# A change to a kernel

A Trainium2 kernel in raw Bass. Each change is traced through the code before it is run; then its result is given, and at the end why.

## The inputs

The reference program's inputs, by name, type and shape:

~~~text
x: float32 [4, 512, 256]
ctx_1024: float32 [4, 64, 256]
L0_attn_w_q: float32 [256, 256]
L0_attn_w_k: float32 [256, 256]
L0_attn_w_v: float32 [256, 256]
L0_attn_w_o: float32 [256, 256]
L0_xattn_wq: float32 [256, 256]
L0_xattn_bq: float32 [256]
L0_xattn_wk: float32 [256, 256]
L0_xattn_bk: float32 [256]
L0_xattn_wv: float32 [256, 256]
L0_xattn_bv: float32 [256]
L0_xattn_wo: float32 [256, 256]
L0_xattn_bo: float32 [256]
L0_ffn_router_w: float32 [8, 256]
L0_ffn_w1: float32 [8, 1024, 256]
L0_ffn_w2: float32 [8, 256, 1024]
~~~

## The kernel

This version passes the check below. Parts that the changes do not touch are left out, as marked.

~~~python
from contextlib import ExitStack
import concourse.bass as bass
from concourse import mybir
F32 = mybir.dt.float32
BF16 = mybir.dt.bfloat16
I32 = mybir.dt.int32
U32 = mybir.dt.uint32
ALU = mybir.AluOpType
ACT = mybir.ActivationFunctionType
AX = mybir.AxisListType
P = 128
NB, S, D = 4, 512, 256
H, HD = 16, 16
SC = 64
T = NB * S
NT = T // P
QT = S // P
KD = D // P
NE, FF = 8, 1024
KF = FF // P
HG = 4
NU = H // HG
# ... lines 23 to 30 stand in the diff
CAP = T // P
NSLOT = (2 * T) // P + NE - 1
# ... lines 33 to 38 stand in the diff
    KB = 1024
    BASE = 16512
    R_CONST = BASE
    R_Q = R_CONST + 11 * KB + 768
    R_K = R_Q + 64 * KB
    R_V = R_K + 64 * KB
    R_O = R_V + 16 * KB
    R_P = R_O + 32 * KB
    R_END = R_P + 20 * KB
    assert R_END <= nc.sbuf_usable_end, (R_END, nc.sbuf_usable_end)
    place = {}
    def sb(name, cols, dt, region, rows=P):
        width = cols * (2 if dt == BF16 else 4)
        at = place.get(region, region)
        place[region] = at + (width + 31) // 32 * 32
        return nc.alloc_sbuf_tensor_at(name, [rows, cols], dt, offset=at)
    def sem(name):
        return ctx.enter_context(nc.semaphore(name))
    def ds(start, n):
        return slice(start, start + n) if isinstance(start, int) else bass.ds(start, n)
    identf = sb("identf", P, F32, R_CONST)
    identb = sb("identb", P, BF16, R_CONST)
    onesrc = sb("onesrc", 512, BF16, R_CONST, 3)
    one = sb("one", 1, F32, R_CONST)
# ... lines 63 to 78 left out
    first = sb("first", QT, F32, R_CONST)
# ... lines 80 to 85 left out
    slot = [sb(f"slot{i}", 2 * QT, U32, R_CONST) for i in range(2)]
# ... lines 87 to 94 left out
    nmx = [sb(f"nmx{i}", HG * QT, F32, R_CONST) for i in range(2)]
    mres = [sb(f"mres{i}", HG * QT, F32, R_CONST) for i in range(2)]
    m3 = [sb(f"m3_{i}", M3W, BF16, R_CONST) for i in range(2)]
# ... lines 98 to 113 stand in the diff
    wn = D * KD
    place[R_V] = R_V
    xr = sb("xr", NT * D, F32, R_V)
    LATE = R_K + 32 * KB
    place[LATE] = LATE
# ... lines 119 to 129 left out
    bq4_s = sb("bq4_s", KD, F32, LATE)
    assert place[LATE] <= R_K + 48 * KB
    X_REG = R_K
# ... lines 133 to 143 stand in the diff
    mres2 = sb("mres2", H * QT, F32, X_REG)
    m32 = sb("m32", 3 * H * QT, BF16, X_REG)
    mT2 = sb("mT2", 2 * P, BF16, X_REG, 3 * 8 * QT)
    assert place[X_REG] <= LATE
    Y_REG = R_K + 48 * KB
    osb = [sb(f"osb{i}", D, F32, Y_REG) for i in range(2)]
    o2 = [sb(f"o2_{i}", D, F32, Y_REG) for i in range(2)]
    ybuf = [sb(f"ybuf{i}", D, F32, Y_REG) for i in range(QT)]
    xTs = sb("xTs", KD * S, F32, Y_REG)
    rec = [sb(f"rec{i}", H, F32, Y_REG) for i in range(2)]
    bst = [sb(f"bst{i}", 6, F32, Y_REG) for i in range(QT)]
# ... lines 155 to 160 stand in the diff
    wexp = sb("wexp", NE * EW, F32, R_Q)
    place[R_O] = R_O
    w1c = [sb(f"w1c{i}", KD * FF, F32, R_O) for i in range(2)]
    hidT = [sb(f"hidT{i}", FF, F32, R_O) for i in range(2)]
    xt = [sb(f"xt{i}", D, F32, R_O) for i in range(2)]
# ... lines 166 to 168 left out
    fst = [sb(f"fst{i}", 6, F32, R_O) for i in range(NT)]
    fmv = sb("fmv", 2 * NT, F32, R_O)
    fve = sb("fve", NT, F32, R_O)
    fnm = sb("fnm", NT, F32, R_O)
    frs = sb("frs", NT, F32, R_O)
# ... lines 174 to 180 stand in the diff
    acc = nc.dram_tensor("acc", [T, D], F32).ap()
    metas = nc.dram_tensor("metas", [(PAD_BLOCK + 1) * P, 2], F32).ap()
    s_w = [sem(f"w{n}_loaded") for n in "qkv"]
# ... lines 184 to 254 left out
    s_fn = sem("final_normed")
    s_fl = sem("final_normed_last")
    s_out = sem("output_stored")
# ... lines 258 to 274 stand in the diff
    s_e = sem("scores_ready")
    s_exp = sem("probs_ready")
    s_pv = sem("pv_done")
    s_oev = sem("o_ready")
    s_vu = sem("v_unit_ready")
    def bank(n, k=1):
        return ps[:, n:n + k, :].rearrange("p a b -> p (a b)")
    FILLED = 13
    LG_STEP, SEL_STEP, POS_STEP, RT = 2, 17, 18, 21
# ... lines 284 to 298 stand in the diff
            for r in range(3):
# ... lines 300 to 365 stand in the diff
        load_residual(3)
        sp.wait_ge(s_k2c[4], 1)
        sp.dma_start(scrk2.rearrange("(m p) r t -> p m (r t)", p=P),
                     k2parts[:, :].rearrange("p (m a) -> p m a", m=KD)).then_inc(s_k2st, 16)
        sp.wait_ge(s_k2st, 16)
        for g, r in enumerate(K_PART):
            sp.dma_start(k2st[HD * g:HD * g + HD, :].rearrange("d (h t) -> d h t", h=H),
                         scrk2[:, r].rearrange("(h d) t -> d h t", d=HD)).then_inc(s_k2, 16)
        for b in range(NB):
# ... lines 375 to 381 left out
            for g, r in enumerate(Q_PART):
                sp.dma_start(qst[HD * g:HD * g + HD, ds(b * H * S, H * S)].rearrange("d (h t) -> d h t", h=H),
                             scr2[ds(b, 1), :, r].rearrange("b (h d) t -> d (b h) t", d=HD)).then_inc(s_q2l, 16)
        def load_expert(e):
            if e > 0:
                sp.wait_ge(s_we, 16 * e)
            sp.dma_start(wexp[:, ds(e * EW, KF * D)].rearrange("p (k n) -> p k n", k=KF),
                         w2T[ds(e, 1)].rearrange("e (k p) n -> p (e k) n", p=P)).then_inc(s_we, 16)
# ... lines 390 to 432 left out
    def _(pool):
        pool.memset(identf[:, :], 0.0).then_inc(s_ident, 1)
        pool.memset(onesrc[:, :], 1.0).then_inc(s_const, 1)
        pool.memset(one[:, :], 1.0).then_inc(s_const, 1)
        pool.memset(ahead[:, 0:1], 0.0).then_inc(s_oev, 1)
        pool.memset(ahead[:, 1:2], 0.0).then_inc(s_oev2, 1)
        pool.memset(ahead[:, 2:3], 0.0).then_inc(s_mrow[1], 16)
        pool.wait_ge(s_ident, 1)
        pool.wait_ge(s_const, 2)
        pool.affine_select(out=identf[:, :], in_=identf[:, :], compare_op=ALU.not_equal, fill=1.0, base=0,
                           pattern=[[-1, P]], channel_multiplier=1).then_inc(s_ident, 1)
        pool.wait_ge(s_ident, 2)
# ... lines 445 to 450 stand in the diff
                v = v.unsqueeze(1)
            return pool.tensor_tensor(to, of, v.to_broadcast(list(of.shape)), ALU.mult)
# ... lines 453 to 479 stand in the diff
            pool.wait_ge(s_msplit, 3 * w + 2)
# ... lines 481 to 500 stand in the diff
            ins.then_inc(s_fill, 1)
        fill(pool.memset(halves[:, :], -0.5))
        fill(pool.memset(onesb[:, :], 1.0))
# ... lines 504 to 507 left out
        for m, op, pattern, cm in ((ltri, ALU.is_gt, [[1, P]], -1), (upto, ALU.is_ge, [[1, NE], [-1, NE]], 0)):
# ... lines 509 to 519 left out
        def split_q2(b):
            pool.wait_ge(s_q2c[2], b + 1)
            p_v = parts2[:, :].rearrange("p (m r t) -> p m r t", m=KD, r=3)
# ... lines 523 to 600 left out
        for b in range(NB):
            sl = slice(QT * b, QT * (b + 1))
            pool.wait_ge(s_fv, 2 * (b + 1))
            pool.tensor_tensor(frs[:, sl], fve[:, sl], halves[:, 0:QT], ALU.pow).then_inc(s_fr, 1)
            pool.wait_ge(s_fr, b + 1)
# ... lines 606 to 631 stand in the diff
            act.activation(o2[n % 2][:, :], ps[:, 2 + n % 2, 0:D], ACT.Copy).then_inc(s_o2[ph], 1)
        def copy_xT(ph, b, pair):
            act.wait_ge(s_tp3[ph], 2 * b + pair + 1)
            act.activation(xTs[:, :].rearrange("p (k t) -> p k t", k=KD)[:, :, 2 * P * pair:2 * P * (pair + 1)],
                           ps[:, 6, :].rearrange("p (k t) -> p k t", k=KD), ACT.Copy).then_inc(s_xTs[ph], 1)
        q_v = parts2[:, :].rearrange("p (m r t) -> p m r t", m=KD, r=3)
        q2t_v = q2t[:, :].rearrange("p (m t) -> p m t", m=KD)
        def q2_out(b, m):
            act.wait_ge(s_q2, 2 * b + m + 1)
            act.wait_ge(s_q2c[3], b)
            act.activation(q2t[:, m * S:(m + 1) * S], ps[:, 7 - m, :], ACT.Identity, bias=bq4_s[:, m:m + 1],
                           scale=SCALE).then_inc(s_q2t, 1)
        def q2_part1(b):
            act.wait_ge(s_q2t, 2 * b + 2)
            act.wait_ge(s_q2st, 16 * b)
            act.activation(q_v[:, :, 0, :], q2t_v, ACT.Copy).then_inc(s_q2c[0], 1)
        def q2_part2(b):
            act.wait_ge(s_q2c[1], b + 1)
            act.activation(q_v[:, :, 1, :], q2t_v, ACT.Copy).then_inc(s_q2c[2], 1)
# ... lines 651 to 702 left out
        def copy_xtT(t, j):
            act.wait_ge(s_tpx, t + 1)
            act.activation(xtT[j % 2][:, :], ps[:, 6, 0:D], ACT.Copy).then_inc(s_xtT, 1)
        def gelu(t, j):
# ... lines 707 to 709 left out
            act.activation(hidT[j % 2][:, :], bank(2 * (j % 2), 2), ACT.Gelu).then_inc(s_h, 1)
# ... lines 711 to 722 left out
        for n in range(NT - QT):
            act.wait_ge(s_fm, n // QT + 1)
            act.activation(xr[:, n * D:(n + 1) * D], xr[:, n * D:(n + 1) * D], ACT.Identity, bias=fmr[:, n:n + 1],
# ... lines 726 to 769 stand in the diff
            dve.tensor_tensor(v2all[:, :].rearrange("p (b n) -> p b n", b=NB),
                              bank(0, 2)[0:SC, :].rearrange("p (b n) -> p b n", b=NB),
                              bv_s[:, :].unsqueeze(1).to_broadcast([SC, NB, D]), ALU.add).then_inc(s_v2, 1)
            dve.tensor_scalar(bq4_s[:, :], bq_s[:, :], SCALE, None, ALU.mult).then_inc(s_bq4, 1)
        def context_k():
# ... lines 775 to 780 left out
            k_v = k2parts[:, :].rearrange("p (m r t) -> p m r t", m=KD, r=3)
            dve.tensor_copy(k_v[:, :, 0, :], k2t_v).then_inc(s_k2c[1], 1)
            dve.wait_ge(s_k2c[1], 1)
            dve.tensor_tensor(k2t_v, k2t_v, k_v[:, :, 0, :], ALU.subtract).then_inc(s_k2c[2], 1)
            dve.wait_ge(s_k2c[2], 1)
# ... lines 786 to 810 stand in the diff
            dve.reciprocal(rec[n % 2][:, :].unsqueeze(2), o_v[:, :, HD:HD + 1]).then_inc(s_rec[ph], 1)
            dve.wait_ge(s_rec[ph], n + 1)
            dve.tensor_tensor(osb[n % 2][:, :].rearrange("p (h d) -> p h d", d=HD), o_v[:, :, 0:HD],
                              rec[n % 2][:, :].unsqueeze(2).to_broadcast([P, H, HD]), ALU.mult).then_inc(s_on[ph], 1)
# ... lines 815 to 863 left out
        def max2_parts(b):
# ... lines 865 to 868 left out
            out3 = m32[:, :].rearrange("p (g r a) -> p g r a", g=2, r=3)
# ... lines 870 to 876 left out
        def max2_T(b, at=6):
# ... lines 878 to 997 left out
        def weigh(t):
# ... lines 999 to 1001 left out
            dve.tensor_scalar(yw[t % 2][:, :], ps[:, 4 + t % 2, 0:D], slot_meta(t, 1), None, ALU.mult).then_inc(s_yw, 1)
# ... lines 1003 to 1007 left out
        for b in range(NB):
# ... lines 1009 to 1019 left out
            dve.tensor_scalar(fnm[:, sl], mean, -1.0, None, ALU.mult).then_inc(s_fv, 1)
        dve.wait_ge(s_fm, NB)
        for n in range(NT - QT, NT):
            dve.tensor_scalar(xr[:, n * D:(n + 1) * D], xr[:, n * D:(n + 1) * D], frs[:, n:n + 1], fmr[:, n:n + 1],
# ... lines 1024 to 1124 stand in the diff
                                   ctx_s[:, k * NB * SC + b * SC:k * NB * SC + (b + 1) * SC],
                                   xwv_s[:, k * D:(k + 1) * D], start=(k == 0), stop=(k == KD - 1))
            mm.then_inc(s_c, 1)
        def context_k():
            for m in range(KD):
                for k in range(KD):
# ... lines 1131 to 1141 stand in the diff
                pe.wait_ge(s_on[ph], n - 1)
            for g in range(NU):
                mm = pe.transpose(ps[:, n % 2, g * P:(g + 1) * P],
                                  oT[:, (n // QT * NU + g) * S + n % QT * P:(n // QT * NU + g) * S + (n % QT + 1) * P],
                                  identf[:, :])
            mm.then_inc(s_tp1[ph], 1)
        def turn_back(ph, n):
# ... lines 1149 to 1151 left out
            for k in range(KD):
                mm = pe.transpose(ps[:, 2 + n % 2, k * P:(k + 1) * P], osb[n % 2][:, k * P:(k + 1) * P], identf[:, :])
            mm.then_inc(s_tp2[ph], 1)
        def out_proj(ph, n):
# ... lines 1156 to 1158 left out
            for k in range(KD):
                mm = pe.matmul(ps[:, 4 + n % 2, 0:D], o2[n % 2][:, k * P:(k + 1) * P],
                               (wo_s, xwo_s)[ph][:, k * D:(k + 1) * D], start=(k == 0), stop=(k == KD - 1))
            mm.then_inc(s_op[ph], 1)
        def turn_x(ph, b, pair):
# ... lines 1164 to 1166 left out
            for i in range(2):
                n = QT * b + 2 * pair + i
                for k in range(KD):
                    mm = pe.transpose(ps[:, 6, k * 2 * P + i * P:k * 2 * P + (i + 1) * P],
# ... lines 1171 to 1182 left out
        def q2_proj(b, m):
            pe.wait_ge(s_xTs[0], 2 * b + 2)
            pe.wait_ge(s_q2t, 2 * b)
            for k in range(KD):
                mm = pe.matmul(ps[:, 7 - m, :], xwq_s[:, k * D + m * P:k * D + (m + 1) * P],
# ... lines 1188 to 1195 left out
        def max2_tile(b, t):
            if not (isinstance(b, int) and b == 0 and t < 2):
                pe.wait_ge(s_m2f, QT * b + t - 1)
            slot = 2 * (t % 2)
            for h in range(H):
                mm = pe.matmul(ps[:, slot + h // 8, (h % 8) * SC:(h % 8 + 1) * SC],
# ... lines 1202 to 1204 left out
        def max2_turn(b, at=6):
            pe.wait_ge(s_m2p, b + 1)
            pe.wait_ge(s_m2c, b)
            for g in range(2):
                mm = pe.transpose(ps[:, at, :].bitcast(BF16)[0:3 * 8 * QT, g * P:(g + 1) * P],
# ... lines 1210 to 1216 left out
        def pv2(b, g):
            pe.wait_ge(s_exp2, H * b + HG * (g + 1))
            pe.wait_ge(s_oev2, NU * b + g + 1)
            for h in range(HG * g, HG * (g + 1)):
                mm = pe.matmul(ps[VW * (h % HG):VW * (h % HG + 1), 7, :], v2u[:, h * VW:(h + 1) * VW],
# ... lines 1222 to 1274 left out
        def logits(b, tiles):
# ... lines 1276 to 1278 left out
            for t in tiles:
                for k in range(KD):
                    mm = pe.matmul(ps[:, 7, t * NE:(t + 1) * NE], xTs[:, k * S + t * P:k * S + (t + 1) * P],
# ... lines 1282 to 1371 left out
    got = run_bass_kernel_spmd(nc, [arrays], core_ids=[0]).results[0]["out_rows"]
    return got.reshape(x.shape)
~~~

## The check

Each version is built for the chip and then run in the instruction-level simulator with its race detector on. The run must end, and the outputs must be finite and agree with the reference within bounds. A version can fail by a data race, a semaphore race, a deadlock, NaN or inf, wrong values, a read of memory that it has not written, or a refusal by the build. The simulator fills memory that was never written with NaN and refuses most reads of bytes that still belong to an earlier tile.

## Change 1, to the kernel above

~~~diff
--- before.py
+++ after.py
@@ -23,8 +23,10 @@
 VW = 32
 SCALE = HD ** -0.5
 EPS = 1e-5
-Q_PART = (0, 0, 1, 1, 0, 2)
-K_PART = (0, 1, 0, 1, 2, 0)
+Q_PART = (0, 1, 2, 0, 1, 0)
+K_PART = (0, 0, 0, 1, 1, 2)
+Q_RUNS = ((0, 3), (3, 2), (5, 1))
+STACK_LOADS = len(Q_RUNS) + len(K_PART)
 ROWS = HD * len(Q_PART)
 MROWS = ROWS + 3
 M3W = 96
@@ -33,6 +35,31 @@
 PAD_BLOCK = NE * CAP
 META_GROUPS = tuple((t, min(t + 4, NSLOT)) for t in range(0, NSLOT, 4))
 NO_TOKEN = 2 * T
+HB = H // 2
+NHB = 2 * NB
+NUN = NB * NU
+KBUF = 4
+MT = HG * (S // P)
+Q_IN = {1: 4, 3: 5, 5: 6, 7: 7}
+K_IN = {2: 4, 4: 5, 6: 6, 8: 7}
+V_IN = {3: (2, 0), 4: (2, 1), 5: (3, 0), 6: (3, 1)}
+QK_AT, V_AT, TURN_AT = 3, 11, 7
+def ring_order():
+    order = [("q", 0), ("k", 0), ("q", 1), ("k", 1), ("v", 0, 0), ("v", 0, 1), ("q", 2), ("k", 2),
+             ("v", 1, 0), ("v", 1, 1), ("q", 3), ("k", 3)]
+    for w in range(NUN):
+        for k in range(MT):
+            order.append(("max", w, k))
+            if k == QK_AT and w - 2 in Q_IN:
+                order.append(("q", Q_IN[w - 2]))
+            if k == QK_AT and w - 2 in K_IN:
+                order.append(("k", K_IN[w - 2]))
+            if k == V_AT and w - 2 in V_IN:
+                order.append(("v",) + V_IN[w - 2])
+            if k == TURN_AT and w > 0:
+                order.append(("turn", w - 1))
+    return order + [("turn", NUN - 1)]
+RING = {use: n for n, use in enumerate(ring_order())}
 def decoder_layer(nc, x, xT, ctxT, wqT, wkT, wvT, woT, xwq, xbq, xwk, xbk, xwv, xbv, xwo, xbo,
                   rwT, w1T, w2T, out):
     ctx = ExitStack()
@@ -98,16 +125,21 @@
     mT = [sb(f"mT{i}", P, BF16, R_CONST, 3 * HG * QT) for i in range(2)]
     assert place[R_CONST] <= R_Q
     qst = sb("qst", NB * H * S, BF16, R_Q, MROWS)
-    kst = sb("kst", NB * H * S, BF16, R_K, MROWS)
+    kst = sb("kst", KBUF * HB * S, BF16, R_K, MROWS)
     vall = sb("vall", NT * D, F32, R_V)
-    parts = [sb(f"parts{i}", KD * 3 * S, BF16, R_O) for i in range(2)]
-    tmp = [sb(f"tmp{i}", KD * S, F32, R_O) for i in range(2)]
-    wq_s = sb("wq_s", KD * D, F32, R_P)
-    wk_s = sb("wk_s", KD * D, F32, R_P)
-    wv_s = sb("wv_s", KD * D, F32, R_P)
-    xTb = [sb(f"xTb{b}", KD * S, F32, (R_O, R_P)[b % 2]) for b in range(NB)]
-    place[R_O] = R_O
-    place[R_P] = R_P
+    W_REG = R_K + 32 * KB
+    place[W_REG] = W_REG
+    parts = [[sb(f"parts{i}{n}", 3 * S, BF16, W_REG) for n in "qk"] for i in range(2)]
+    tmp = [[sb(f"tmp{i}{n}", S, F32, W_REG) for n in "qk"] for i in range(2)]
+    wq_s = sb("wq_s", KD * D, F32, W_REG)
+    wk_s = sb("wk_s", KD * D, F32, W_REG)
+    wv_s = sb("wv_s", KD * D, F32, W_REG)
+    wq_p = sb("wq_p", KD * D, F32, W_REG)
+    wk_p = sb("wk_p", KD * D, F32, W_REG)
+    assert place[W_REG] <= R_K + 64 * KB
+    place[R_Q] = R_Q + 48 * KB
+    xTb = [sb(f"xTb{b}", KD * S, F32, R_Q) for b in range(NB)]
+    assert place[R_Q] <= R_K
     oT = sb("oT", NB * NU * S, F32, R_O)
     probs = [sb(f"probs{i}", S, F32, R_P) for i in range(8)]
     vu = [sb(f"vu{i}", QT * HG * VW, F32, R_P) for i in range(2)]
@@ -133,11 +165,11 @@
     place[X_REG] = X_REG
     k2st = sb("k2st", H * NB * SC, BF16, X_REG, MROWS)
     v2all = sb("v2all", NB * D, F32, X_REG, SC)
+    k2t = sb("k2t", KD * NB * SC, F32, X_REG)
     v2u = sb("v2u", H * VW, F32, X_REG)
+    assert place[X_REG] <= R_K + 16 * KB
     q2t = sb("q2t", KD * S, F32, X_REG)
     parts2 = sb("parts2", KD * 3 * S, BF16, X_REG)
-    k2t = sb("k2t", KD * NB * SC, F32, X_REG)
-    k2parts = sb("k2parts", KD * 3 * NB * SC, BF16, X_REG)
     place[R_P] = R_P
     probs2 = [sb(f"probs2_{i}", S, F32, R_P) for i in range(8)]
     nmx2 = sb("nmx2", H * QT, F32, X_REG)
@@ -155,6 +187,7 @@
     mv = sb("mv", 2 * QT, F32, Y_REG)
     ve = sb("ve", QT, F32, Y_REG)
     rstd = sb("rstd", QT, F32, Y_REG)
+    k2parts = sb("k2parts", KD * 3 * NB * SC, BF16, Y_REG)
     assert place[Y_REG] <= R_K + 64 * KB
     EW = KF * D
     place[R_Q] = R_Q
@@ -174,7 +207,7 @@
     fmr = sb("fmr", NT, F32, R_O)
     assert place[R_O] <= R_P
     ps = ctx.enter_context(nc.psum_tensor("ps", [P, 8, 512], F32))
-    scr = [nc.dram_tensor(f"scr{n}", [NB, D, 3, S], BF16).ap() for n in "qk"]
+    scr = [nc.dram_tensor(f"scr{n}", [NHB, 3, P, S], BF16).ap() for n in "qk"]
     scr2 = nc.dram_tensor("scr_q2", [NB, D, 3, S], BF16).ap()
     scrk2 = nc.dram_tensor("scr_k2", [D, 3, NB * SC], BF16).ap()
     x2d = nc.dram_tensor("x2d", [T, D], F32).ap()
@@ -258,17 +291,15 @@
     s_xT = [sem(f"xT_loaded_{b}") for b in range(NB)]
     s_ident = sem("ident_ready")
     s_const = sem("const_ready")
-    s_proj = sem("proj_ready")
     s_p1 = sem("part1_ready")
-    s_r1 = sem("rest1_ready")
     s_p2 = sem("part2_ready")
-    s_p3 = sem("part3_ready")
-    s_vev = sem("v_ready")
-    s_st = [sem("q_parts_stored"), sem("k_parts_stored")]
-    s_stack = sem("stacks_loaded")
+    s_p3 = [sem(f"part3_ready_{n}") for n in range(2)]
+    s_st = [[sem(f"{n}_parts_stored_{i}") for n in "qk"] for i in range(2)]
+    s_stack = [sem(f"stacks_loaded_{n}") for n in range(2)]
     s_ones = sem("ones_rows_loaded")
-    s_mready = sem("max_scores_ready")
-    s_mfree = sem("max_scores_used")
+    s_turn = sem("weight_columns_sorted")
+    s_mready = sem("ring_ready")
+    s_mfree = sem("ring_used")
     s_msplit = sem("max_split_step")
     s_m3 = sem("max_parts_ready")
     s_mrow = [sem("max_rows_even_loaded"), sem("max_rows_odd_loaded")]
@@ -284,15 +315,14 @@
     def slot_meta(t, c):
         return mt[:, 2 * t + c:2 * t + c + 1]
     block = ctx.enter_context(nc.Block())
-    MT = HG * QT
-    def max_tile(w, k):
-        return k if isinstance(w, int) and w == 0 else (MT + 1) * w - 1 + k + k // 8
-    def max_turned(w, last=False):
-        return (MT + 1) * w + (MT if last else MT + 8)
-    def tile_slot(j, k, first=False):
-        return (k if first else (MT + 1) * j - 1 + k + k // 8) % 4
-    def proj_bank(b, which):
-        return 4 + 2 * ((3 * b + which) % 2)
+    def ready(*use):
+        return RING[use] + 1
+    def ring_bank(*use):
+        return RING[use] % 4
+    def q_cols(w, h):
+        return (w * HG + h) * S
+    def k_cols(w, h):
+        return (w * HG + h) % (KBUF * HB) * S
     def max2_rows(queue, b):
         queue.wait_ge(s_m2c, b + 1)
         for hh in range(2):
@@ -300,66 +330,92 @@
                 queue.dma_start(qst[ROWS + r:ROWS + r + 1, ds(b * H * S + hh * H * S // 2, H * S // 2)]
                              .rearrange("p (a t) -> p a t", t=P),
                              mT2[8 * QT * r:8 * QT * (r + 1), hh * P:(hh + 1) * P]).then_inc(s_m2l, 16)
-    def third_part(engine, b, qk):
-        p_v = parts[qk][:, :].rearrange("p (m r t) -> p m r t", m=KD, r=3)
-        engine.tensor_tensor(p_v[:, :, 2, :], tmp[qk][:, :].rearrange("p (m t) -> p m t", m=KD), p_v[:, :, 1, :],
-                             ALU.subtract).then_inc(s_p3, 1)
+    def third_part(engine, hb, qk):
+        part = parts[hb % 2][qk]
+        engine.tensor_tensor(part[:, 2 * S:3 * S], tmp[hb % 2][qk][:, :], part[:, S:2 * S],
+                             ALU.subtract).then_inc(s_p3[hb % 2], 1)
     @block.sync
     def _(sp):
         def load_x(b):
             sp.dma_start(xTb[b][:, :].rearrange("p (k n) -> p k n", k=KD),
                          xT.rearrange("(k p) n -> p k n", p=P)[:, :, b * S:(b + 1) * S]).then_inc(s_xT[b], 16)
-        for i, (w_s, w) in enumerate(((wq_s, wqT), (wk_s, wkT), (wv_s, wvT))):
+        def load_w(i, w_s, w):
             sp.dma_start(w_s[:, :].rearrange("p (k n) -> p k n", k=KD), w.rearrange("(k p) n -> p k n", p=P)).then_inc(s_w[i], 16)
-            if i == 0:
-                load_x(0)
-        for b in range(1, NB):
-            load_x(b)
+        load_x(0)
+        load_w(0, wq_s, wqT)
+        load_w(1, wk_s, wkT)
+        load_w(2, wv_s, wvT)
+        load_x(1)
         sp.wait_ge(s_const, 1)
         sp.dma_start(kst[ROWS:MROWS, :].rearrange("p (a b) -> p a b", b=512),
-                     onesrc[:, :].unsqueeze(1).to_broadcast([3, NB * H * S // 512, 512])).then_inc(s_ones, 16)
+                     onesrc[:, :].unsqueeze(1).to_broadcast([3, KBUF * HB * S // 512, 512])).then_inc(s_ones, 16)
+        def store_parts(hb):
+            for qk in range(2):
+                sp.wait_ge(s_p3[hb % 2], hb // 2 * 2 + qk + 1)
+                sp.dma_start(scr[qk][hb].rearrange("r p t -> p r t"),
+                             parts[hb % 2][qk][:, :].rearrange("p (r t) -> p r t", r=3)).then_inc(s_st[hb % 2][qk], 16)
+        def load_stacks(hb):
+            if hb >= KBUF:
+                sp.wait_ge(s_exp, HG * QT * 2 * (hb - KBUF + 1))
+            if hb == 6:
+                sp.wait_ge(s_mready, ready("v", 1, 1))
+            if hb == 7:
+                sp.wait_ge(s_mready, max(ready("v", 3, 1), ready("k", 7)))
+            if hb >= 2:
+                sp.wait_ge(s_stack[hb % 2], 16 * STACK_LOADS * (hb // 2))
+            at = hb * HB * S
+            sp.wait_ge(s_st[hb % 2][0], 16 * (hb // 2 + 1))
+            for g, n in Q_RUNS:
+                sp.dma_start(qst[HD * g:HD * (g + n), at:at + HB * S],
+                             scr[0][hb, 0:n].rearrange("r (d h) t -> (r d) (h t)", d=HD)).then_inc(s_stack[hb % 2], 16)
+            at = hb % KBUF * HB * S
+            sp.wait_ge(s_st[hb % 2][1], 16 * (hb // 2 + 1))
+            for g, r in enumerate(K_PART):
+                sp.dma_start(kst[HD * g:HD * (g + 1), at:at + HB * S],
+                             scr[1][hb, r].rearrange("(d h) t -> d (h t)", d=HD)).then_inc(s_stack[hb % 2], 16)
+        def max_rows(w):
+            sp.wait_ge(s_mfree, ready("turn", w))
+            for r in range(3):
+                sp.dma_start(qst[ROWS + r:ROWS + r + 1, q_cols(w, 0):q_cols(w + 1, 0)].rearrange("p (a t) -> p a t", t=P),
+                             mT[w % 2][HG * QT * r:HG * QT * (r + 1), :]).then_inc(s_mrow[w % 2], 16)
+        store_parts(0)
+        load_stacks(0)
+        store_parts(1)
+        load_stacks(1)
+        load_x(2)
+        load_x(3)
+        store_parts(2)
         sp.wait_ge(s_pad, 1)
         sp.dma_start(metas.rearrange("(p a) c -> p (a c)", p=P), pad_meta[:, :]).then_inc(s_padded, 16)
-        def make_stacks(b):
-            for qk in range(2):
-                sp.wait_ge(s_p3, 2 * b + qk + 1)
-                sp.dma_start(scr[qk][ds(b, 1)].rearrange("b (m p) r t -> p (b m) (r t)", p=P),
-                             parts[qk][:, :].rearrange("p (m a) -> p m a", m=KD)).then_inc(s_st[qk], 16)
-            sp.wait_ge(s_stack, 192 * b)
-            for qk, stack, part in ((0, qst, Q_PART), (1, kst, K_PART)):
-                sp.wait_ge(s_st[qk], 16 * (b + 1))
-                for g, r in enumerate(part):
-                    sp.dma_start(stack[HD * g:HD * g + HD, ds(b * H * S, H * S)].rearrange("d (h t) -> d h t", h=H),
-                                 scr[qk][ds(b, 1), :, r].rearrange("b (h d) t -> d (b h) t", d=HD)).then_inc(s_stack, 16)
-        def max_rows(w, j, last=False):
-            sp.wait_ge(s_mfree, max_turned(w, last) + 1)
-            for r in range(3):
-                sp.dma_start(qst[ROWS + r:ROWS + r + 1, ds(w * HG * S, HG * S)].rearrange("p (a t) -> p a t", t=P),
-                             mT[j % 2][HG * QT * r:HG * QT * (r + 1), :]).then_inc(s_mrow[j % 2], 16)
-        for b in range(NB - 1):
-            make_stacks(b)
-        max_rows(0, 0)
-        make_stacks(NB - 1)
-        with sp.Fori(0, NB - 1) as b:
-            for j in range(NU):
-                max_rows(NU * b + j + 1, j + 1)
+        max_rows(0)
+        load_stacks(2)
+        max_rows(1)
+        store_parts(3)
+        max_rows(2)
+        load_stacks(3)
+        for w in range(3, NUN - 3):
+            max_rows(w)
+            if 4 <= w < 12 and w % 2 == 0:
+                store_parts(2 + w // 2)
+            if 4 <= w < 12 and w % 2 == 1:
+                load_stacks(2 + w // 2)
         def load_residual(b):
             sp.wait_ge(s_vu, 2 + NU * (b + 1))
             sl = slice(QT * b, QT * (b + 1))
             sp.dma_start(xr[:, :].rearrange("p (n d) -> p n d", d=D)[:, sl, :],
                          x.rearrange("(n p) d -> p n d", p=P)[:, sl, :]).then_inc(s_xr[b], 16)
-        max_rows(NU * (NB - 1) + 1, 1)
+        max_rows(NUN - 3)
         sp.wait_ge(s_pv, (NB - 1) * NU * QT)
         for w_s, w in ((wo_s, woT), (xwk_s, xwk), (xwv_s, xwv), (ctx_s, ctxT), (xwq_s, xwq), (xwo_s, xwo), (rw_s, rwT)):
             sp.dma_start(w_s[:, :].rearrange("p (k n) -> p k n", k=KD), w.rearrange("(k p) n -> p k n", p=P)).then_inc(s_late, 16)
-        max_rows(NU * (NB - 1) + 2, 2)
+        max_rows(NUN - 2)
         for b_s, bias in ((bq_s, xbq), (bk_s, xbk)):
             sp.dma_start(b_s[:, :], bias[:, :]).then_inc(s_late, 16)
         for b_s, bias, rows in ((bv_s, xbv, SC), (bo_s, xbo, P)):
             sp.dma_start(b_s[:, :], bias.unsqueeze(0).to_broadcast([rows, D])).then_inc(s_late, 16)
         load_residual(0)
         load_residual(1)
-        max_rows(NU * (NB - 1) + 3, 3, True)
+        max_rows(NUN - 1)
         sp.dma_start(k2st[ROWS:MROWS, :].rearrange("p (a b) -> p a b", b=512),
                      onesrc[:, :].unsqueeze(1).to_broadcast([3, H * NB * SC // 512, 512])).then_inc(s_k2, 16)
         load_residual(2)
@@ -445,6 +501,7 @@
         pool.tensor_copy(identb[:, :], identf[:, :]).then_inc(s_ident, 1)
         for i in range(2):
             pool.memset(m3[i][:, :], 0.0).then_inc(s_m3, 1)
+        pool.wait_ge(s_m3, 2)
         def copy(to, of):
             v = one[0:of.shape[0], :]
             for _ in of.shape[2:]:
@@ -453,27 +510,28 @@
         pad_v = pad_meta[:, :].rearrange("p (a c) -> p a c", c=2)
         pool.memset(pad_v[:, :, 1], 0.0)
         pool.memset(pad_v[:, :, 0].bitcast(I32), NO_TOKEN).then_inc(s_pad, 1)
-        def split_rest(b):
-            for qk in range(2):
-                pool.wait_ge(s_p2, 2 * b + qk + 1)
-                third_part(pool, b, qk)
+        def split_rest(hb, qk):
+            pool.wait_ge(s_p2, 2 * hb + qk + 1)
+            third_part(pool, hb, qk)
         for par in range(2):
             pool.memset(vu[par][:, :], 1.0).then_inc(s_vu, 1)
-        def v_unit(u, b, j):
-            pool.wait_ge(s_vu, u + 2)
-            if isinstance(u, int) and u < 2:
-                pass
+        def v_unit(u):
+            b, j = u // NU, u % NU
+            if u < 2:
+                pool.wait_ge(s_vu, 2)
             else:
+                pool.wait_ge(s_vu, u + 1)
                 pool.wait_ge(s_pv, 4 * u - 4)
+            pool.wait_ge(s_mfree, ready("v", b, 1))
             copy(
                 vu[j % 2][:, :].rearrange("p (t h c) -> p t h c", t=QT, h=HG)[:, :, :, 0:HD],
-                vall[:, ds(b * QT * D, QT * D)].rearrange("p (t n) -> p t n", t=QT)[:, :, HG * HD * j:HG * HD * (j + 1)]
+                vall[:, b * QT * D:(b + 1) * QT * D].rearrange("p (t n) -> p t n", t=QT)[:, :, HG * HD * j:HG * HD * (j + 1)]
                 .rearrange("p t (h d) -> p t h d", h=HG)).then_inc(s_vu, 1)
-        def max_parts(w, j):
-            pool.wait_ge(s_mfree, max_tile(w, MT - 1) + 1)
-            mx, rs, out3 = nmx[j % 2], mres[j % 2], m3[j % 2][:, 0:3 * HG * QT].rearrange("p (r a) -> p r a", r=3)
-            if not (isinstance(w, int) and w < 2):
-                pool.wait_ge(s_mready, max_turned(w - 2) + 1)
+        def max_parts(w):
+            pool.wait_ge(s_mfree, ready("max", w, MT - 1))
+            mx, rs, out3 = nmx[w % 2], mres[w % 2], m3[w % 2][:, 0:3 * HG * QT].rearrange("p (r a) -> p r a", r=3)
+            if w >= 2:
+                pool.wait_ge(s_mready, ready("turn", w - 2))
             copy(out3[:, 0, :], mx[:, :]).then_inc(s_msplit, 1)
             pool.wait_ge(s_msplit, 3 * w + 1)
             pool.tensor_tensor(rs[:, :], mx[:, :], out3[:, 0, :], ALU.subtract).then_inc(s_msplit, 1)
@@ -481,20 +539,19 @@
             copy(out3[:, 1, :], rs[:, :]).then_inc(s_msplit, 1)
             pool.wait_ge(s_msplit, 3 * w + 3)
             pool.tensor_tensor(out3[:, 2, :], rs[:, :], out3[:, 1, :], ALU.subtract).then_inc(s_m3, 1)
-        split_rest(NB - 2)
-        max_parts(0, 0)
-        split_rest(NB - 1)
-        pool.wait_ge(s_vev, NB)
-        v_unit(0, 0, 0)
-        max_parts(1, 1)
-        v_unit(1, 0, 1)
-        for j in range(2, NU):
-            max_parts(j, j)
-            v_unit(j, 0, j)
-        with pool.Fori(1, NB) as b:
-            for j in range(NU):
-                max_parts(NU * b + j, j)
-                v_unit(NU * b + j, b, j)
+        for hb in range(1, 4):
+            for qk in range(2):
+                split_rest(hb, qk)
+        for u in range(2):
+            v_unit(u)
+            max_parts(u)
+        for u in range(2, NUN):
+            if u - 2 in Q_IN:
+                split_rest(Q_IN[u - 2], 0)
+            if u - 2 in K_IN:
+                split_rest(K_IN[u - 2], 1)
+            max_parts(u)
+            v_unit(u)
         filled = [0]
         def fill(ins):
             filled[0] += 1
@@ -606,26 +663,35 @@
             pool.tensor_tensor(fmr[:, sl], fnm[:, sl], frs[:, sl], ALU.mult).then_inc(s_fm, 1)
     @block.scalar
     def _(act):
-        for b in range(NB):
-            for qk in range(2):
-                act.wait_ge(s_proj, 3 * b + qk + 1)
-                act.wait_ge(s_st[qk], 16 * b)
-                p_v = parts[qk][:, :].rearrange("p (m r t) -> p m r t", m=KD, r=3)
-                act.activation(p_v[:, :, 0, :], ps[:, proj_bank(b, qk):proj_bank(b, qk) + 2, :], ACT.Copy,
-                               scale=SCALE if qk == 0 else 1.0).then_inc(s_p1, 1)
-                act.wait_ge(s_r1, 2 * b + qk + 1)
-                act.activation(p_v[:, :, 1, :], tmp[qk][:, :].rearrange("p (m t) -> p m t", m=KD), ACT.Copy).then_inc(s_p2, 1)
-            act.wait_ge(s_proj, 3 * b + 3)
-            act.activation(vall[:, ds(b * QT * D, QT * D)], bank(proj_bank(b, 2), 2), ACT.Copy).then_inc(s_vev, 1)
+        def part1(hb, qk):
+            act.wait_ge(s_mready, ready("qk"[qk], hb))
+            if hb >= 2:
+                act.wait_ge(s_st[hb % 2][qk], 16 * (hb // 2))
+            act.activation(parts[hb % 2][qk][:, 0:S], ps[:, ring_bank("qk"[qk], hb), :], ACT.Copy,
+                           scale=SCALE if qk == 0 else 1.0).then_inc(s_p1, 1)
+        def part2(hb, qk):
+            act.wait_ge(s_mfree, ready("qk"[qk], hb))
+            act.activation(parts[hb % 2][qk][:, S:2 * S], tmp[hb % 2][qk][:, :], ACT.Copy).then_inc(s_p2, 1)
         def exps(u):
             for n in range(HG * QT):
                 act.wait_ge(s_e, HG * QT * u + n + 1)
-                if n % HG == 0 and not (isinstance(u, int) and 4 * u + n // HG < 2):
+                if n % HG == 0 and 4 * u + n // HG >= 2:
                     act.wait_ge(s_pv, 4 * u + n // HG - 1)
                 act.activation(probs[n % 8][:, :], ps[:, 4 + n % 3, :], ACT.Exp).then_inc(s_exp, 1)
-        act.wait_ge(s_proj, 3 * NB)
-        exps(0)
-        with act.Fori(1, NB * NU) as u:
+                if u in Q_IN and n == 6:
+                    part1(Q_IN[u], 0)
+                if u in Q_IN and n == 9:
+                    part2(Q_IN[u], 0)
+                if u in K_IN and n == 6:
+                    part1(K_IN[u], 1)
+                if u in K_IN and n == 9:
+                    part2(K_IN[u], 1)
+        for hb in range(4):
+            for qk in range(2):
+                part1(hb, qk)
+            for qk in range(2):
+                part2(hb, qk)
+        for u in range(NUN):
             exps(u)
         def copy_o2(ph, n):
             act.wait_ge(s_tp2[ph], n + 1)
@@ -726,44 +792,62 @@
                            scale=frs[:, n:n + 1]).then_inc(s_fn, 1)
     @block.vector
     def _(dve):
-        def rest_of_part1(b, qk):
-            dve.wait_ge(s_p1, 2 * b + qk + 1)
-            dve.wait_ge(s_p3, 2 * b)
-            at = proj_bank(b, qk)
+        def rest_of_part1(hb, qk):
+            dve.wait_ge(s_p1, 2 * hb + qk + 1)
+            if hb >= 2:
+                dve.wait_ge(s_p3[hb % 2], hb // 2 * 2)
             dve.scalar_tensor_tensor(
-                out=tmp[qk][:, :].rearrange("p (m t) -> p m t", m=KD), in0=ps[:, at:at + 2, :],
-                scalar=SCALE if qk == 0 else 1.0,
-                in1=parts[qk][:, :].rearrange("p (m r t) -> p m r t", m=KD, r=3)[:, :, 0, :],
-                op0=ALU.mult, op1=ALU.subtract).then_inc(s_r1, 1)
-        def row_max(w, k, j):
-            if k == 0 and not (isinstance(w, int) and w < 2):
+                out=tmp[hb % 2][qk][:, :], in0=ps[:, ring_bank("qk"[qk], hb), :],
+                scalar=SCALE if qk == 0 else 1.0, in1=parts[hb % 2][qk][:, 0:S],
+                op0=ALU.mult, op1=ALU.subtract).then_inc(s_mfree, 1)
+        def v_out(b, i):
+            dve.wait_ge(s_mready, ready("v", b, i))
+            dve.tensor_copy(vall[:, (b * QT + 2 * i) * D:(b * QT + 2 * i + 2) * D],
+                            ps[:, ring_bank("v", b, i), :]).then_inc(s_mfree, 1)
+        def row_max(w, k):
+            if k == 0 and w >= 2:
                 dve.wait_ge(s_m3, w + 1)
-            n = max_tile(w, k)
-            dve.wait_ge(s_mready, n + 1)
-            slot = tile_slot(j, k, isinstance(w, int) and w == 0)
-            dve.tensor_reduce(nmx[j % 2][:, k:k + 1], ps[:, slot, :], AX.X, ALU.max,
+            dve.wait_ge(s_mready, ready("max", w, k))
+            dve.tensor_reduce(nmx[w % 2][:, k:k + 1], ps[:, ring_bank("max", w, k), :], AX.X, ALU.max,
                               negate=True).then_inc(s_mfree, 1)
-        def max_T(w, b, j, last=False):
-            n = max_turned(w, last)
-            dve.wait_ge(s_mready, n + 1)
-            dve.wait_ge(s_mrow[j % 2], 48 * (2 * b + j // 2) + 16 * (j % 2))
-            slot = j % 4
-            dve.tensor_copy(mT[j % 2][:, :], ps[:, slot, :].bitcast(BF16)[0:3 * HG * QT, 0:P]).then_inc(s_mfree, 1)
-        for b in range(NB):
-            w = b - 2
-            for qk in range(2):
-                rest_of_part1(b, qk)
-                if w < 0:
-                    dve.wait_ge(s_p2, 2 * b + qk + 1)
-                    third_part(dve, b, qk)
-                if w == 1:
-                    for k in range(MT // 2 * qk, MT // 2 * (qk + 1)):
-                        row_max(w, k, w)
-                        if k == 7:
-                            max_T(0, 0, 0)
-                if w == 0:
-                    for k in ((0, 1, 2, 3), range(4, MT))[qk]:
-                        row_max(w, k, w)
+        def max_T(w):
+            dve.wait_ge(s_mready, ready("turn", w))
+            if w >= 2:
+                dve.wait_ge(s_mrow[w % 2], 48 * (w // 2) + 16 * (w % 2))
+            dve.tensor_copy(mT[w % 2][:, :],
+                            ps[:, ring_bank("turn", w), :].bitcast(BF16)[0:3 * HG * QT, 0:P]).then_inc(s_mfree, 1)
+        def unit_maxima(w):
+            for k in range(MT):
+                row_max(w, k)
+                if k == QK_AT and w - 2 in Q_IN:
+                    rest_of_part1(Q_IN[w - 2], 0)
+                if k == QK_AT and w - 2 in K_IN:
+                    rest_of_part1(K_IN[w - 2], 1)
+                if k == V_AT and w - 2 in V_IN:
+                    v_out(*V_IN[w - 2])
+                if k == TURN_AT and w > 0:
+                    max_T(w - 1)
+        for qk, (w_s, w_p) in enumerate(((wq_s, wq_p), (wk_s, wk_p))):
+            dve.wait_ge(s_w[qk], 16)
+            dve.tensor_copy(w_p[:, :].rearrange("p (a d h) -> p a d h", d=HD, h=HB),
+                            w_s[:, :].rearrange("p (a h d) -> p a d h", d=HD, h=HB)).then_inc(s_turn, 1)
+        for qk in range(2):
+            rest_of_part1(0, qk)
+        for qk in range(2):
+            dve.wait_ge(s_p2, qk + 1)
+            third_part(dve, 0, qk)
+        for qk in range(2):
+            rest_of_part1(1, qk)
+        for i in range(2):
+            v_out(0, i)
+        for qk in range(2):
+            rest_of_part1(2, qk)
+        for i in range(2):
+            v_out(1, i)
+        for qk in range(2):
+            rest_of_part1(3, qk)
+        for w in range(2):
+            unit_maxima(w)
         def context_v():
             dve.wait_ge(s_c, 1)
             dve.wait_ge(s_late, 16 * 11)
@@ -786,25 +870,18 @@
             dve.tensor_copy(k_v[:, :, 1, :], k2t_v).then_inc(s_k2c[3], 1)
             dve.wait_ge(s_k2c[3], 1)
             dve.tensor_tensor(k_v[:, :, 2, :], k2t_v, k_v[:, :, 1, :], ALU.subtract).then_inc(s_k2c[4], 1)
-        def unit(u, b, j, last):
-            for k in range(MT):
-                if not (last and j >= 2):
-                    row_max(u + 2, k, j + 2)
-                if k == 7 and not (last and j == 3):
-                    max_T(u + 1, b, j + 1, last and j == 2)
-            if last and j == 2:
+        def unit(u):
+            if u + 2 < NUN:
+                unit_maxima(u + 2)
+            if u == NUN - 2:
+                max_T(NUN - 1)
                 context_v()
-            if last and j == 3:
+            if u == NUN - 1:
                 context_k()
             dve.wait_ge(s_pv, 4 * u + 4)
-            for qk in range(2):
-                dve.wait_ge(s_st[qk], 16 * NB)
-            dve.tensor_copy(oT[:, ds(u * S, S)], ps[:, 7, :]).then_inc(s_oev, 1)
-        with dve.Fori(0, NB - 1) as b:
-            for j in range(NU):
-                unit(NU * b + j, b, j, False)
-        for j in range(NU):
-            unit(NU * (NB - 1) + j, NB - 1, j, True)
+            dve.tensor_copy(oT[:, u * S:(u + 1) * S], ps[:, 7, :]).then_inc(s_oev, 1)
+        for u in range(NUN):
+            unit(u)
         def norm_o(ph, n):
             o_v = ps[:, n % 2, :].rearrange("p (h c) -> p h c", c=VW)
             dve.wait_ge(s_tp1[ph], n + 1)
@@ -1024,101 +1101,107 @@
                               ALU.mult, ALU.add).then_inc(s_fl, 1)
     @block.tensor
     def _(pe):
-        def max_half(w, k, j):
+        def ring_free(*use):
+            n = RING[use]
+            if n >= 4:
+                pe.wait_ge(s_mfree, n - 3)
+        def max_half(w, k):
             h, qt = k // QT, k % QT
-            n = max_tile(w, k)
-            if not (isinstance(w, int) and n < 4):
-                pe.wait_ge(s_mfree, n - 3)
-            pe.matmul(ps[:, tile_slot(j, k, isinstance(w, int) and w == 0), :],
-                      qst[0:ROWS, ds((w * HG + h) * S + qt * P, P)],
-                      kst[0:ROWS, ds((w * HG + h) * S, S)], start=True, stop=True).then_inc(s_mready, 1)
-        def max_turn(w, j, last=False):
+            ring_free("max", w, k)
+            pe.matmul(ps[:, ring_bank("max", w, k), :], qst[0:ROWS, q_cols(w, h) + qt * P:q_cols(w, h) + (qt + 1) * P],
+                      kst[0:ROWS, k_cols(w, h):k_cols(w, h) + S], start=True, stop=True).then_inc(s_mready, 1)
+        def max_turn(w):
             pe.wait_ge(s_m3, w + 3)
-            pe.wait_ge(s_mfree, max_turned(w, last) - 3)
-            pe.transpose(ps[:, j % 4, :].bitcast(BF16)[0:M3W, 0:P], m3[j % 2][:, :], identb[:, :]).then_inc(s_mready, 1)
-        def project(b, which, between):
-            at = proj_bank(b, which)
-            if which == 0:
+            ring_free("turn", w)
+            pe.transpose(ps[:, ring_bank("turn", w), :].bitcast(BF16)[0:M3W, 0:P], m3[w % 2][:, :],
+                         identb[:, :]).then_inc(s_mready, 1)
+        def project(hb, qk):
+            b, m = hb // 2, hb % 2
+            if m == 0 and qk == 0:
                 pe.wait_ge(s_xT[b], 16)
-            if b == 0:
-                pe.wait_ge(s_w[which], 16)
-            pe.wait_ge(*((s_r1, 2 * b), (s_vev, b), (s_r1, 2 * b + 1))[which])
-            for i in range(KD if which < 2 else QT):
+            if hb == 0:
+                pe.wait_ge(s_turn, qk + 1)
+            ring_free("qk"[qk], hb)
+            for k in range(KD):
+                mm = pe.matmul(ps[:, ring_bank("qk"[qk], hb), :],
+                               (wq_p, wk_p)[qk][:, k * D + m * P:k * D + (m + 1) * P],
+                               xTb[b][:, k * S:(k + 1) * S], start=(k == 0), stop=(k == KD - 1))
+            mm.then_inc(s_mready, 1)
+        def project_v(b, i):
+            if (b, i) == (0, 0):
+                pe.wait_ge(s_w[2], 16)
+            ring_free("v", b, i)
+            for half in range(2):
                 for k in range(KD):
-                    if which < 2:
-                        mm = pe.matmul(ps[:, at + i, :], (wq_s, wk_s)[which][:, k * D + i * P:k * D + (i + 1) * P],
-                                       xTb[b][:, k * S:(k + 1) * S], start=(k == 0), stop=(k == KD - 1))
-                    else:
-                        mm = pe.matmul(ps[:, at + i // 2, (i % 2) * D:(i % 2 + 1) * D],
-                                       xTb[b][:, k * S + i * P:k * S + (i + 1) * P],
-                                       wv_s[:, k * D:(k + 1) * D], start=(k == 0), stop=(k == KD - 1))
-                if i == (KD if which < 2 else QT) - 1:
-                    mm.then_inc(s_proj, 1)
-                between()
-        for b in range(NB):
-            w, at = b - 2, [0]
-            def between():
-                for _ in range((0, 2, 3)[which] if w == 0 else 2 if w == 1 else 0):
-                    if at[0] == 0 and w == 0:
-                        pe.wait_ge(s_ident, 3)
-                        pe.wait_ge(s_stack, 192)
-                    if at[0] == 8 and w == 1:
-                        max_turn(0, 0)
-                    if at[0] < MT:
-                        max_half(w, at[0], w)
-                        at[0] += 1
-            for which in range(3):
-                project(b, which, between)
+                    t = k * S + (2 * i + half) * P
+                    mm = pe.matmul(ps[:, ring_bank("v", b, i), half * D:(half + 1) * D], xTb[b][:, t:t + P],
+                                   wv_s[:, k * D:(k + 1) * D], start=(k == 0), stop=(k == KD - 1))
+            mm.then_inc(s_mready, 1)
+        for hb in range(4):
+            if hb >= 2:
+                for i in range(2):
+                    project_v(hb - 2, i)
+            for qk in range(2):
+                project(hb, qk)
+        pe.wait_ge(s_ident, 3)
+        def next_half(w, k):
+            if k == 0 and w % 2 == 0:
+                pe.wait_ge(s_stack[w // 2 % 2], 16 * STACK_LOADS * (w // 4 + 1))
+            max_half(w, k)
+            if k == QK_AT and w - 2 in Q_IN:
+                project(Q_IN[w - 2], 0)
+            if k == QK_AT and w - 2 in K_IN:
+                project(K_IN[w - 2], 1)
+            if k == V_AT and w - 2 in V_IN:
+                project_v(*V_IN[w - 2])
+        for w in range(2):
+            for k in range(MT):
+                next_half(w, k)
+                if k == TURN_AT and w > 0:
+                    max_turn(w - 1)
         pe.wait_ge(s_ones, 16)
-        pe.wait_ge(s_vev, NB)
-        pe.wait_ge(s_r1, 2 * NB)
         def exp_tile(u, n):
             kt, h = n // HG, n % HG
             if n >= 3:
                 pe.wait_ge(s_exp, HG * QT * u + n - 2)
-            pe.matmul(ps[:, 4 + n % 3, :], kst[:, ds((u * HG + h) * S + kt * P, P)],
-                      qst[:, ds((u * HG + h) * S, S)], start=True, stop=True).then_inc(s_e, 1)
-        def pv(u, b, kt, j):
+            pe.matmul(ps[:, 4 + n % 3, :], kst[:, k_cols(u, h) + kt * P:k_cols(u, h) + (kt + 1) * P],
+                      qst[:, q_cols(u, h):q_cols(u, h) + S], start=True, stop=True).then_inc(s_e, 1)
+        def pv(u, kt):
             if kt == 0:
                 pe.wait_ge(s_oev, u + 1)
                 pe.wait_ge(s_vu, u + 3)
             pe.wait_ge(s_exp, HG * QT * u + HG * (kt + 1))
             for h in range(HG):
                 mm = pe.matmul(ps[VW * h:VW * (h + 1), 7, :],
-                               vu[j % 2][:, (kt * HG + h) * VW:(kt * HG + h + 1) * VW],
+                               vu[u % 2][:, (kt * HG + h) * VW:(kt * HG + h + 1) * VW],
                                probs[(kt % 2) * HG + h][:, :], start=(kt == 0), stop=(kt == QT - 1))
             mm.then_inc(s_pv, 1)
         HALVES = (3, 4, 3, 3, 3)
-        def unit(u, b, j, last):
-            has_t, has_m = not (last and j == 3), not (last and j >= 2)
-            if has_m and j == 2:
-                pe.wait_ge(s_stack, 192 * (b + 2))
-            half_at, n_e, turned = 0, 0, False
-            pe.wait_ge(s_mrow[j % 2], 48 * (2 * b + j // 2 + 1) + 16 * (j % 2))
+        def unit(u):
+            w, at, turned = u + 2, 0, False
+            pe.wait_ge(s_mrow[u % 2], 48 * (u // 2 + 1) + 16 * (u % 2))
             for kt in range(QT):
                 for h in range(HG):
                     exp_tile(u, HG * kt + h)
-                    if half_at == 8 and has_m or n_e == 7 and has_t and not has_m:
-                        if not turned:
-                            max_turn(u + 1, j + 1, not has_m)
-                            turned = True
-                    n_e += 1
-                    if has_m and h < HALVES[kt]:
-                        max_half(u + 2, half_at, j + 2)
-                        half_at += 1
+                    if not turned and (w < NUN and at == TURN_AT + 1 or u == NUN - 2 and HG * kt + h == 7):
+                        max_turn(u + 1)
+                        turned = True
+                    if w < NUN and h < HALVES[kt]:
+                        next_half(w, at)
+                        at += 1
                     if h == 2 and kt > 0:
-                        pv(u, b, kt - 1, j)
-                    if last and h == 3 and (j, kt) == (2, 2):
+                        pv(u, kt - 1)
+                    if (u, kt, h) == (NUN - 2, 2, 3):
                         context_v()
-                    if last and h == 3 and (j, kt) == (3, 0):
+                    if (u, kt, h) == (NUN - 1, 0, 3):
                         context_k()
-            if has_m:
-                for h2 in range(half_at, 16):
-                    max_half(u + 2, h2, j + 2)
-            pv(u, b, QT - 1, j)
+            if w < NUN:
+                for k in range(at, MT):
+                    next_half(w, k)
+            pv(u, QT - 1)
         def context_v():
             pe.wait_ge(s_late, 16 * 11)
-            pe.wait_ge(s_mfree, max_tile(NB * NU - 1, MT - 1) + 1)
+            pe.wait_ge(s_mfree, ready("turn", NUN - 1))
             for b in range(NB):
                 for k in range(KD):
                     mm = pe.matmul(ps[0:SC, b // 2, (b % 2) * D:(b % 2 + 1) * D],
@@ -1131,11 +1214,8 @@
                     mm = pe.matmul(ps[:, 2, m * NB * SC:(m + 1) * NB * SC], xwk_s[:, k * D + m * P:k * D + (m + 1) * P],
                                    ctx_s[:, k * NB * SC:(k + 1) * NB * SC], start=(k == 0), stop=(k == KD - 1))
             mm.then_inc(s_c, 1)
-        with pe.Fori(0, NB - 1) as b:
-            for j in range(NU):
-                unit(NU * b + j, b, j, False)
-        for j in range(NU):
-            unit(NU * (NB - 1) + j, NB - 1, j, True)
+        for u in range(NUN):
+            unit(u)
         pe.wait_ge(s_oev, NB * NU + 1)
         def turn_o(ph, n):
             if n >= 2:
~~~

### Trace

1. The diff, hunk by hunk.
 - Constants: `Q_PART`/`K_PART` reordered; `Q_RUNS`, `STACK_LOADS` = 9, `HB` = 8, `NUN` = 16, `KBUF` = 4, `MT` = 16, and a global ring order `RING`.
 - SBUF: `kst` halves to four buffers; `parts`, `tmp`, weights and sorted weights go to `W_REG`; `xTb` overlays the last 16 KiB of `qst`; `k2t` and `k2parts` move.
 - DRAM `scr` is laid out by half batch. Semaphores: `s_proj`, `s_r1`, `s_vev` go; `s_p3`, `s_st`, `s_stack` split by parity; `s_turn` is new.
 - Helpers `ready`, `ring_bank`, `q_cols`, `k_cols`.
 - Sync: new store/load order. Pool: `split_rest` interleaved, `v_unit` waits on `s_mfree`. Scalar: parts inside `exps`. Vector: weight sort, ring consumers, loops unrolled. Tensor: projections through ring banks 0-3.

2. Space. `W_REG`: `parts` 4·3072 + `tmp` 4·2048 + five weights of 2048 = 30720 B, against 32768. `xTb` is 4·4096 at `R_Q + 48 * KB`, ending exactly at `R_K`. X: 8192 (`k2st`) + 4096 + 2048 + 2048 = 16384, which meets its assert with equality. Y: 12288 + 128 (`rec`) + 128 (`bst`) + 96 + 3072 = 15712, against 16384. All asserts hold.

3. Does the column sort agree with the stack loads? `"p (a h d) -> p a d h"` gives a = 512/128 = 4, that is (k, half). Output partition is d·8+h inside a half. `"r (d h) t -> (r d) (h t)"` has r stride 128·512 = 16·(8·512), so it merges, and lands 16 rows per part. The K load gives d rows of h·t. Head slot is hb·8+h, equal to `q_cols`. Pairs of parts become (0,0),(1,0),(2,0),(0,1),(1,1),(0,2): the same six products, so the arithmetic is intact.

4. Ring order on both engines. Listed: q0 k0 q1 k1 v00 v01 q2 k2 v10 v11 q3 k3. PE runs `project_v(hb - 2, i)` before hb 2 and 3, giving that order; Vector's prologue gives it too. In a unit the extras come after k = 3 and k = 11, the turn after k = 7. PE `unit` issues the turn at `at == TURN_AT + 1`, before half 8. Turn 15 is PE's at u = 14, n = 7 and Vector's at u = 14. Length is 12+256+16+12 = 296. Every use increments `s_mready` once and `s_mfree` once, so the counts are meaningful.

5. Is a ring bank overwritten while Scalar still reads it? `part1` reads the bank, then `dve.wait_ge(s_p1, 2 * hb + qk + 1)` precedes the Vector read, whose completion is the `s_mfree` that `ring_free` awaits (n-3). The three engines are thus never in one bank together. The Trainium skill's PSUM page makes same bank-and-quadrant access by two engines an error; these waits exclude it.

6. Can the inserted projections deadlock? Unit u = 1, w = 3: q4 follows half 3, issued at n = 4. Halves 4, 5, 6 need halves 1, 2, 3 freed. Half 7 (n = 8) needs q4 freed, hence `part1(4, 0)` after exp 6. Exp 6 is already issued, and `s_st[0][0]` ≥ 32 comes from `store_parts(2)`, before `max_rows(0)`. `part2` after exp 9 waits only on the freeing of q4. No cycle arises.
 Middle: `part1(6, 0)` in unit 5 needs `s_st[0][0]` ≥ 48, from `store_parts(4)` after `max_rows(4)` (turn 4, unit 3). Pool splits k4 at u = 4, before `max_parts(4)`, fed by unit 2.
 Last: k7 in unit 8 needs `store_parts(5)`, after `max_rows(6)` in unit 5. Available.

7. Sync queue against PE's stack waits. hb 2 is wanted at w = 4 (unit 2), loaded after `max_rows(0)`. hb 3 at w = 6 (unit 4), after `max_rows(2)` (unit 1). hb 4 at w = 8 (unit 6), after `max_rows(5)` (unit 4). hb 7 at w = 14 (unit 12), after `max_rows(11)` (unit 10). Each load precedes its need without waiting on it.

8. Semaphores shared by DMAs. The DMA page of the Trainium skill says two DMAs in flight on one semaphore can fill each other's count. `sp.wait_ge(s_stack[hb % 2], 16 * STACK_LOADS * (hb // 2))` drains hb-2 before hb is issued; PE waits 144, 288, 432, 576. For `s_mrow`, `max_T(w)` waits for the rows of w-2. `s_p3[0]` has Vector then Pool increments: `rest_of_part1(2, ...)` waits for 2 before Pool can reach hb 2. Settled by that wait.

9. `kst` reuse: load hb 4 waits `s_exp` ≥ 32, so units 0 and 1 have read buffer 0; hb 7 waits 128, units 6 and 7. Ones rows 96-98 are outside rows 0-95 and persist.

10. `xTb` under `qst`: load hb 6 waits for `ready("v", 1, 1)`, yet q3 and k3 read `xTb[1]` later. Is that a race? The same load also follows `s_st[0][0]` ≥ 64, which derives from project(q,6), later on PE than k3. It is ordered. hb 7 waits for k7 and v(3,1), the last readers of `xTb[2]` and `xTb[3]`.

11. Later overlays. `W_REG` under the late weights: they wait `s_pv` ≥ 48 (units 0-11), while k7 is projected in unit 8 and `load_stacks(7)` already awaited the stores. `k2st`, `v2all`, `k2t`, `v2u` lie in buffers 0-1, last read by units 8-11. Their visible writers follow that `s_pv` wait or PE's context steps in units 14 and 15. `q2t`, `parts2` lie in buffers 2-3; their shown writers follow `s_q2`, after unit 15. Writers of `m32` and `mT2` are mostly unprinted.

12. Removed waits. Vector's `s_st` wait before `oT` guarded `parts` in `R_O`, which no longer live there. `s_vev` is replaced by `ready("v", b, 1)`, covering both halves. `act.wait_ge(s_proj, 3 * NB)` guarded weights under `probs`; those moved also. `s_turn` guards `wq_p`/`wk_p`, and `s_xT[b]` is awaited at the first q of each batch, ahead of its V.

13. Context: `ready("turn", NUN - 1)` = 296 frees banks 0-2 before `context_v` and `context_k`. Vector reaches `max_T(15)` before awaiting `s_c`. Reuse of `probs`, `vu`, `nmx`, `m3` has a wait each: `s_pv`, `s_pv` ≥ 4u-4, `s_m3` ≥ w+1, turn w-2.

14. Weighing: no fault found. The riskiest access is the hb 6 load over `xTb[1]`, closed by `sp.wait_ge(s_st[hb % 2][0], 16 * (hb // 2 + 1))`. What remains is hidden early use of buffers 2-3. The forecast is a pass.

Verdict before the run: it passes the check (chance of passing: 84 in 100).

### Result

The version passed the check. It also gave the right result on a Trainium2 chip.

## Why change 1 passed

A near version was refused by the build:

~~~text
AssertionError: matmul: the stationary operand (lhsT) lowers to [[512, 128], [1, 16], [16, 8]], which must be a [K, M] pattern with exactly one free dimension (got 3 dims including the partition dim); slice or rearrange lhsT so its free dims merge (the compiler back end: "RHS AP can only have one free dimension")
  line 1444, in kernel: decoder_layer(nc, **args)
  line 1095, in decoder_layer: @block.tensor
  line 1138, in _: project(hb, qk)
  line 1119, in project: mm = pe.matmul(ps[:, ring_bank("qk"[qk], hb), :],
~~~

From that version to this one:

~~~diff
--- before.py
+++ after.py
@@ -135,4 +135,6 @@
     wk_s = sb("wk_s", KD * D, F32, W_REG)
     wv_s = sb("wv_s", KD * D, F32, W_REG)
+    wq_p = sb("wq_p", KD * D, F32, W_REG)
+    wk_p = sb("wk_p", KD * D, F32, W_REG)
     assert place[W_REG] <= R_K + 64 * KB
     place[R_Q] = R_Q + 48 * KB
@@ -296,4 +298,5 @@
     s_stack = [sem(f"stacks_loaded_{n}") for n in range(2)]
     s_ones = sem("ones_rows_loaded")
+    s_turn = sem("weight_columns_sorted")
     s_mready = sem("ring_ready")
     s_mfree = sem("ring_used")
@@ -825,4 +828,8 @@
                 if k == TURN_AT and w > 0:
                     max_T(w - 1)
+        for qk, (w_s, w_p) in enumerate(((wq_s, wq_p), (wk_s, wk_p))):
+            dve.wait_ge(s_w[qk], 16)
+            dve.tensor_copy(w_p[:, :].rearrange("p (a d h) -> p a d h", d=HD, h=HB),
+                            w_s[:, :].rearrange("p (a h d) -> p a d h", d=HD, h=HB)).then_inc(s_turn, 1)
         for qk in range(2):
             rest_of_part1(0, qk)
@@ -1114,9 +1121,9 @@
                 pe.wait_ge(s_xT[b], 16)
             if hb == 0:
-                pe.wait_ge(s_w[qk], 16)
+                pe.wait_ge(s_turn, qk + 1)
             ring_free("qk"[qk], hb)
             for k in range(KD):
                 mm = pe.matmul(ps[:, ring_bank("qk"[qk], hb), :],
-                               (wq_s, wk_s)[qk][:, k * D + m * P:k * D + (m + 1) * P].rearrange("p (h d) -> p d h", d=HD),
+                               (wq_p, wk_p)[qk][:, k * D + m * P:k * D + (m + 1) * P],
                                xTb[b][:, k * S:(k + 1) * S], start=(k == 0), stop=(k == KD - 1))
             mm.then_inc(s_mready, 1)
~~~

The riskiest place is the new head order inside a half batch. The stack loads need output partition d·8+h, so the weight columns feeding `project` must be sorted the same way.

The near version sorted them inside the stationary operand, with `.rearrange("p (h d) -> p d h", d=HD)`. The build refused this: lhsT lowered to `[[512, 128], [1, 16], [16, 8]]`, two free dimensions, and it "must be a [K, M] pattern with exactly one free dimension". Steps 1 and 16 cannot merge. That rule comes from the message.

This version sorts once on the Vector engine. `dve.tensor_copy(w_p[:, :].rearrange("p (a d h) -> p a d h", d=HD, h=HB), ...)` writes `wq_p` and `wk_p`. The matmul then takes `(wq_p, wk_p)[qk][:, k * D + m * P:k * D + (m + 1) * P]`, a plain run of 128 columns.

By the code, the two new accesses are ordered: Vector waits `s_w[qk]` ≥ 16, and the tensor queue waits `s_turn` ≥ `qk + 1` before the first projection of each kind. The two buffers add 4096 bytes, so `W_REG` holds 30720 of 32768.

The overlay of `xTb[1]` by the hb 6 stack load is also ordered. `s_st[0][0]` ≥ 64 needs hb 6 projected, which comes after k3 on the tensor queue. A version without that wait was not run.

The trace in hindsight. Steps 3 and 12 carry the decisive part: the sort matches the loads, and `s_turn` guards the sorted weights. No step tested whether the stationary operand has one free dimension, the rule that refused the near version.

Step 10 is false where it calls k7 and v(3,1) "the last readers of `xTb[2]` and `xTb[3]`". `project` takes `b = hb // 2` and `project_v` is given `b` itself, so both read `xTb[3]`. The last reader of `xTb[2]` is v(2,1), after half 11 of w = 6, earlier on the same queue, so the conclusion stands.

The byte sums, the ring length 296 and the semaphore counts recount correctly. Step 11 left the writers of `m32` and `mT2` open as unprinted. The pass, and the separate right result on a chip, show no failure there in those runs.

To carry over. When a change reorders weight columns for a matmul, check that the stationary slice still lowers to one free dimension. If a copy does the sorting instead, check the wait before the copy and the wait before the first matmul that reads it.
